# A change to a kernel

A Trainium2 kernel in Tile. Each change is traced through the code before it is run; then its result is given, and at the end why.

## The inputs

From the reference program:

~~~python
kernel_name = 'mk_adj_ffn_d1_adj_512_3b07e3'
def setup_inputs(seed: int = 0):
    np.random.seed(seed)
    _w = jnp.asarray
    def _rec_inputs():
        import jax
        import jax.numpy as jnp
        _gk = jax.random.key(seed)
        x = -0.0005207 + 1.001 * jax.random.normal(jax.random.fold_in(_gk, 1), (4096, 512), jnp.float32)
        _w = (1.0 + jnp.arange(4096, dtype=jnp.float32)) ** -0.5
        _w = _w / _w.mean()
        _pij = jnp.clip(0.00390625 * _w[:, None] * _w[None, :], 0.0, 1.0)
        _a = jax.random.uniform(jax.random.fold_in(_gk, 2), (4096, 4096)) < _pij
        _af = _a.astype(jnp.float32)
        adj = _af
        return x, adj
    x, adj = _rec_inputs()
    def _L0_gnn_setup():
        import jax, jax.numpy as jnp
        import numpy as np
        N = 4096
        INPUT_DIM = 512
        KEY_DIM = 64
        OUT_DIM = 512
        N_HEADS = 8
        IDENTITY_BIAS = 0.01
        MASK_VAL = 1e+16
        def _xavier(key, shape, gain=np.sqrt(2.0)):
            std = gain * np.sqrt(2.0 / (shape[-2] + shape[-1]))
            return jax.random.normal(key, shape, dtype=jnp.float32) * np.float32(std)
        key = jax.random.key(seed)
        kx, ka, kk, kq, kv, ko = jax.random.split(key, 6)
        node_matrix = jax.random.normal(kx, (N, INPUT_DIM), dtype=jnp.float32)
        adjacency_matrix = jax.random.bernoulli(ka, 0.01, (N, N)).astype(jnp.float32)
        Wks = _xavier(kk, (N_HEADS, INPUT_DIM, KEY_DIM))
        Wqs = _xavier(kq, (N_HEADS, INPUT_DIM, KEY_DIM))
        Wvs = _xavier(kv, (N_HEADS, INPUT_DIM, KEY_DIM))
        Wo = _xavier(ko, (N_HEADS, KEY_DIM, OUT_DIM))
        return {'node_matrix': node_matrix, 'adjacency_matrix': adjacency_matrix, 'Wks': Wks, 'Wqs': Wqs, 'Wvs': Wvs, 'Wo': Wo}
    _L0_gnn_all = _L0_gnn_setup()
    _L0_gnn_in = {k: v for k, v in _L0_gnn_all.items() if k in ('Wks', 'Wqs', 'Wvs', 'Wo', )}
    del _L0_gnn_all
    def _L0_ffn_setup():
        import jax, jax.numpy as jnp
        import numpy as np
        B, T, D = (4, 2048, 512)
        E, H, K = (8, 512, 2)
        key = jax.random.key(seed)
        ks = jax.random.split(key, 8)
        s_in = 1.0 / np.sqrt(D)
        s_h = 1.0 / np.sqrt(H)
        return {'x': jax.random.normal(ks[0], (B, T, D), dtype=jnp.float32), 'Wg': jax.random.uniform(ks[1], (D, E), jnp.float32, -s_in, s_in), 'bg': jax.random.uniform(ks[2], (E,), jnp.float32, -s_in, s_in), 'W1': jax.random.uniform(ks[3], (E, D, H), jnp.float32, -s_in, s_in), 'b1': jax.random.uniform(ks[4], (E, H), jnp.float32, -s_in, s_in), 'W2': jax.random.uniform(ks[5], (E, H, H), jnp.float32, -s_h, s_h), 'b2': jax.random.uniform(ks[6], (E, H), jnp.float32, -s_h, s_h)}
    _L0_ffn_all = _L0_ffn_setup()
    _L0_ffn_in = {k: v for k, v in _L0_ffn_all.items() if k in ('Wg', 'bg', 'W1', 'b1', 'W2', 'b2', )}
    del _L0_ffn_all
    return {
        "x": x,
        "adj": adj,
        "L0_gnn_Wks": _L0_gnn_in["Wks"],
        "L0_gnn_Wqs": _L0_gnn_in["Wqs"],
        "L0_gnn_Wvs": _L0_gnn_in["Wvs"],
        "L0_gnn_Wo": _L0_gnn_in["Wo"],
        "L0_ffn_Wg": _L0_ffn_in["Wg"],
        "L0_ffn_bg": _L0_ffn_in["bg"],
        "L0_ffn_W1": _L0_ffn_in["W1"],
        "L0_ffn_b1": _L0_ffn_in["b1"],
        "L0_ffn_W2": _L0_ffn_in["W2"],
        "L0_ffn_b2": _L0_ffn_in["b2"],
    }
~~~

## The kernel

This version passes the check below. Parts that the changes do not touch are left out, as marked.

~~~python
from contextlib import ExitStack
import concourse.bass as bass
import concourse.tile as tile
from concourse import mybir
from concourse.bass import ts
from concourse.masks import make_identity
from concourse._compat import with_exitstack
F32 = mybir.dt.float32
BF16 = mybir.dt.bfloat16
I32 = mybir.dt.int32
U16 = mybir.dt.uint16
AF = mybir.ActivationFunctionType
ALU = mybir.AluOpType
AX = mybir.AxisListType
PSUM = bass.MemoryType.PSUM
DRAM = bass.MemoryType.DRAM
P = 128
# ... lines 18 to 21 left out
ROOM = [
# ... lines 23 to 29 left out
def kernel_body(
# ... lines 31 to 33 left out
    adj: bass.AP,
# ... lines 35 to 41 left out
    b1: bass.AP,
# ... lines 43 to 45 left out
):
    nc = tc.nc
    dram = ctx.enter_context(tc.tile_pool(name="dram", bufs=1, space=DRAM))
    flag_d = dram.tile([1, 1], I32, name="flag_d")
    fast(tc, dram, flag_d, x, adj, Wks, Wqs, Wvs, Wo, Wg, bg, W1, b1, W2, b2, out)
    with tc.tile_pool(name="flag", bufs=1) as fp:
        flag = fp.tile([1, 1], I32, name="flag")
        nc.sync.dma_start(out=flag, in_=flag_d)
        bad = nc.values_load(
            flag[:, 0:1], min_val=0, max_val=1,
            skip_runtime_bounds_check_because="a sum of comparisons, at most 1",
        )
    with tc.If(bad > 0):
        general(tc, x, adj, Wks, Wqs, Wvs, Wo, Wg, bg, W1, b1, W2, b2, out)
def fast(tc, dram, flag_d, x, adj, Wks, Wqs, Wvs, Wo, Wg, bg, W1, b1, W2, b2, out):
    with ExitStack() as ctx:
        _fast(ctx, tc, dram, flag_d, x, adj, Wks, Wqs, Wvs, Wo, Wg, bg, W1, b1, W2, b2, out)
def _fast(ctx, tc, dram, flag_d, x, adj, Wks, Wqs, Wvs, Wo, Wg, bg, W1, b1, W2, b2, out):
    nc = tc.nc
    N, D = x.shape
    H, _, KD = Wks.shape
    E, _, HID = W1.shape
    DC = D // P
    HC = HID // P
    NT = N // P
    TB = 512
    TPB = TB // P
    NP = H * KD // P
# ... lines 74 to 80 stand in the diff
    R = N + P
    NB = (2 * N + E * (P - 1)) // P
    W = D + 4
    ctx.enter_context(tc.manual_schedule())
    kv_d = dram.tile([N + 1, KVW], I32, name="kv_d")
    q_d = dram.tile([P, NP, N], F32, name="q_d")
    xs_d = dram.tile([E * R + P, W], F32, name="xs_d")
    const = ctx.enter_context(tc.tile_pool(name="const", bufs=1))
    ident = const.tile([P, P], F32, name="ident")
    make_identity(nc, ident)
    eye = const.tile([P, P], F32, name="eye")
    nc.vector.tensor_scalar_mul(eye, ident, float(EYE_EXTRA))
    eps = const.tile([P, 1], F32, name="eps")
    nc.vector.memset(eps, EPS)
    bits = const.tile([P, NW, 16], U16, name="bits")
# ... lines 96 to 99 left out
    nc.gpsimd.affine_select(
        out=below, in_=below, pattern=[[1, P]], compare_op=ALU.is_gt, fill=0.0,
# ... lines 102 to 105 left out
    own_words = const.tile([P, NT, NW], U16, name="own_words")
    idx = []
    for i in range(NT):
        idx.append(const.tile([P, sum(ROOM[i])], I32, name=f"idx{i}"))
    over = const.tile([P, NT], F32, name="over")
    sums = const.tile([P, NT, H], F32, name="sums")
    wg = const.tile([P, DC, E], F32, name="wg")
    bg_sb = const.tile([P, E], F32, name="bg_sb")
    count = const.tile([P, E], BF16, name="count")
    nc.vector.memset(count, 0.0)
    start_e = const.tile([P, E], F32, name="start_e")
    nc.gpsimd.iota(start_e, pattern=[[R, E]], base=0, channel_multiplier=0,
                   allow_small_or_imprecise_dtypes=True)
    before = const.tile([P, E, E], F32, name="before")
    nc.vector.memset(before, 0.0)
    for e in range(1, E):
        nc.vector.memset(before[:, e, :e], 1.0)
    blank = const.tile([P, W], F32, name="blank")
# ... lines 124 to 168 stand in the diff
        cls = lp.tile([P, GL, 3, NT], BF16, tag="cls", name=f"cls_{g}")
        nc.vector.tensor_mul(cls[:, :, 1], ind[:, :, 0], ind[:, :, 1])
        nc.vector.tensor_sub(cls[:, :, 0], ind[:, :, 0], cls[:, :, 1])
        nc.vector.tensor_sub(cls[:, :, 2], ind[:, :, 1], cls[:, :, 1])
        C = GL * 3 * NT
        pre = psp.tile([P, GL, 3, NT], F32, tag=ptag, name=f"pre_{g}")
        tot = psp.tile([P, GL, 3, NT], F32, tag=ptag, name=f"tot_{g}")
        flat = cls.rearrange("p t c b -> p (t c b)")
        nc.tensor.matmul(tot.rearrange("p t c b -> p (t c b)"), ones, flat, start=True, stop=True)
        nc.tensor.matmul(pre.rearrange("p t c b -> p (t c b)"), below, flat, start=True, stop=True)
        scan = lp.tile([P, GL, 3, NT], F32, tag="scan", name=f"scan_{g}")
        nc.vector.tensor_tensor_scan(
            scan.rearrange("p t c b -> p (t c b)"), keep, tot.rearrange("p t c b -> p (t c b)"),
            initial=0.0, op0=ALU.mult, op1=ALU.add,
        )
        num = lp.tile([P, GL, 3], F32, tag="num", name=f"num_{g}")
        nc.vector.tensor_copy(num, scan[:, :, :, NT - 1])
        nc.vector.tensor_sub(scan, scan, tot)
        rank = lp.tile([P, GL, 3, NT], F32, tag="rank", name=f"rank_{g}")
        nc.vector.tensor_add(rank, scan, pre)
        room = rooms[g]
        spill = lp.tile([P, GL, 2], F32, tag="spill", name=f"spill_{g}")
        nc.vector.tensor_sub(spill, num[:, :, 0:3:2], room[:, :, 0:3:2])
        nc.vector.tensor_scalar_max(spill, spill, 0.0)
        need = lp.tile([P, GL, 2], F32, tag="need", name=f"need_{g}")
        nc.vector.tensor_add(need[:, :, 0], num[:, :, 1], spill[:, :, 0])
        nc.vector.tensor_add(need[:, :, 1], need[:, :, 0], spill[:, :, 1])
        nc.vector.tensor_tensor(
            over[:, t0 : t0 + GL], need[:, :, 1], room[:, :, 1], op=ALU.is_gt
        )
        shift = lp.tile([P, GL, 2], F32, tag="shift", name=f"shift_{g}")
# ... lines 200 to 202 left out
        base = lp.tile([P, GL], F32, tag="base", name=f"base_{g}")
        nc.vector.tensor_add(base, room[:, :, 0], room[:, :, 1])
        place = lp.tile([P, GL, NT], F32, tag="place", name=f"place_{g}")
        part = lp.tile([P, GL, NT], F32, tag="part", name=f"part_{g}")
        past = lp.tile([P, GL, NT], F32, tag="past", name=f"past_{g}")
        def wide(a):
            return a.unsqueeze(2).to_broadcast(F)
# ... lines 210 to 216 left out
            nc.vector.tensor_scalar_sub(past, past, BIG)
            dst = place if c == 0 else part
            nc.vector.tensor_mul(dst, past, cls[:, :, c])
        nc.vector.tensor_add(place, place, part)
        nc.vector.tensor_add(past, rank[:, :, 1], wide(room[:, :, 0]))
        nc.vector.tensor_scalar_sub(past, past, BIG)
        nc.vector.tensor_mul(past, past, cls[:, :, 1])
        nc.vector.tensor_add(place, place, past)
        whole = lp.tile([P, GL, NT], I32, tag="whole", name=f"whole_{g}")
        nc.vector.tensor_scalar_add(whole, place, BIG)
        low = lp.tile([P, GL, NT], I32, tag="low", name=f"low_{g}")
# ... lines 228 to 236 stand in the diff
    slot_p = [None] * NT
# ... lines 238 to 244 stand in the diff
        nc.gpsimd.iota(iota_s, pattern=[[1, 32]], base=0, channel_multiplier=0,
                       allow_small_or_imprecise_dtypes=True)
        key1 = lists_pool.tile([P, 1], F32, name="key1")
# ... lines 248 to 255 stand in the diff
        rooms = []
        for g in range(NT // GL):
            rm = lp.tile([P, GL, 3], F32, name=f"room{g}")
            for t in range(GL):
                for c in range(3):
                    nc.gpsimd.memset(rm[:, t, c : c + 1], float(P * ROOM[g * GL + t][c]))
            rooms.append(rm)
        wp = s1.enter_context(tc.tile_pool(name="wqkv", bufs=1))
        adjp = s1.enter_context(tc.tile_pool(name="adj", bufs=4))
        work = s1.enter_context(tc.tile_pool(name="p1", bufs=2))
        block = s1.enter_context(tc.tile_pool(name="p1b", bufs=1))
        ps_t = s1.enter_context(tc.tile_pool(name="ps1t", bufs=1, space=PSUM))
        ps_m = s1.enter_context(tc.tile_pool(name="ps1m", bufs=3, space=PSUM))
        ps_w = s1.enter_context(tc.tile_pool(name="ps1w", bufs=2, space=PSUM))
        ps_l = s1.enter_context(tc.tile_pool(name="ps1l", bufs=2, space=PSUM))
        words = wp.tile([P, NT, NT, NW], U16, name="words")
        wpat = wp.tile([P, P], F32, name="wpat")
# ... lines 273 to 283 stand in the diff
        zero = wp.tile([1, KVW], I32, name="zero")
        nc.gpsimd.memset(zero, 0)
        nc.gpsimd.dma_start(out=kv_d[0:1, :], in_=zero)
        xts, ats, xns = {}, {}, {}
# ... lines 288 to 298 stand in the diff
        for n, src in (("k", Wks), ("v", Wvs), ("q", Wqs)):
            w[n] = wp.tile([P, DC, H, KD], F32, name=f"w{n}")
            for c in range(DC):
                nc.scalar.dma_start(
                    out=w[n][:, c], in_=src[:, ts(c, P), :].rearrange("h p k -> p h k")
                )
            w[n] = w[n].rearrange("p c h k -> p c (h k)")
        load_x(1)
        load_a(0)
        load_a(1)
        xTs = {}
        def norm(i):
            xt = xts.pop(i)
            stats = work.tile([P, nc.vector.BN_STATS_DIM], F32, tag="stats", name=f"st_{i}")
            nc.vector.bn_stats(stats, xt)
            mv = work.tile([P, nc.vector.BN_AGGR_DIM], F32, tag="mv", name=f"mv_{i}")
            nc.vector.bn_aggr(mv, stats)
            rstd = work.tile([P, 1], F32, tag="rstd", name=f"rstd_{i}")
            nc.scalar.activation(rstd, mv[:, 1:2], AF.Sqrt, bias=eps)
            nc.vector.reciprocal(rstd, rstd)
            xns[i] = work.tile([P, D], F32, tag="xn", name=f"xn_{i}")
            nc.vector.tensor_scalar(
                xns[i], xt, mv[:, 0:1], rstd, op0=ALU.subtract, op1=ALU.mult
            )
        def turn_x(i):
            b, t = divmod(i, TPB)
            xn = xns.pop(i)
            pt = ps_t.tile([P, DC, P], F32, tag="pt", name=f"pt_{i}")
            for c in range(DC):
                nc.tensor.transpose(pt[:, c, :], xn[:, ts(c, P)], ident)
            if t == 0:
# ... lines 330 to 377 stand in the diff
        for i in range(NT):
# ... lines 379 to 385 stand in the diff
                nc.scalar.dma_start(out=wg, in_=Wg.rearrange("(c p) e -> p c e", p=P))
                nc.scalar.dma_start(out=bg_sb, in_=bg.partition_broadcast(P))
                nc.scalar.dma_start(out=xs_d[E * R : E * R + P, :], in_=blank)
# ... lines 389 to 398 stand in the diff
            for c in range(DC):
                nc.tensor.matmul(
                    pk, xT[:, c, ts(t, P)], w["k"][:, c, :], start=(c == 0), stop=(c == DC - 1)
                )
            for c in range(DC):
# ... lines 404 to 416 stand in the diff
                    pq = ps_m.tile([P, TB], F32, tag="mm", name=f"pq_{b}_{p}")
                    for c in range(DC):
                        nc.tensor.matmul(
                            pq, w["q"][:, c, ts(p, P)], xT[:, c, :],
                            start=(c == 0), stop=(c == DC - 1),
# ... lines 422 to 428 stand in the diff
    xs_ = {}
    scatters = []
    with ExitStack() as s2:
        ps_m = s2.enter_context(tc.tile_pool(name="ps_m", bufs=2, space=PSUM))
        ps_o = s2.enter_context(tc.tile_pool(name="ps_o", bufs=2, space=PSUM))
        small = s2.enter_context(tc.tile_pool(name="small", bufs=2, side="right"))
        mid = s2.enter_context(tc.tile_pool(name="mid", bufs=1, side="right"))
        s3 = ExitStack()
        ps_s = s3.enter_context(tc.tile_pool(name="ps_s", bufs=3, space=PSUM))
        ps_k = s3.enter_context(tc.tile_pool(name="ps_k", bufs=1, space=PSUM))
        kvp = s3.enter_context(tc.tile_pool(name="kvp", bufs=9))
        step = s3.enter_context(tc.tile_pool(name="step", bufs=3))
        qp = s3.enter_context(tc.tile_pool(name="qp", bufs=1))
# ... lines 442 to 447 left out
        for i in range(NT):
            ta, tm, tb = ROOM[i]
# ... lines 450 to 452 left out
            while a_ or b_:
                if a_:
                    order.append(a_.pop(0))
                if b_:
                    order.append(b_.pop(0))
            for k, (kind, at) in enumerate(order):
                s = len(steps)
                steps.append(dict(i=i, kind=kind, at=at, k=k, last=k == len(order) - 1))
                for u in range(2 if kind in ("own", "mid") else 1):
                    units.append((s, u))
        first_unit, last_unit = {}, {}
        for n, (s, u) in enumerate(units):
# ... lines 465 to 467 left out
        for s, st in enumerate(steps):
# ... lines 469 to 473 left out
        for n, (s, u) in enumerate(units):
            unit_at.setdefault(s, n)
        later = {}
        def at(n, job):
            later.setdefault(n, []).append(job)
        def gather(s):
            st = steps[s]
            g = kvp.tile([P, KVW], I32, tag="kv", name=f"kv_{s}")
            i = st["i"]
            if st["kind"] == "own":
                nc.sync.dma_start(
                    out=g[:, : 2 * HD], in_=kv_d[1 + i * P : 1 + (i + 1) * P, : 2 * HD]
                )
            else:
                nc.gpsimd.indirect_dma_start(
                    out=g, out_offset=None, in_=kv_d,
                    in_offset=bass.IndirectOffsetOnAxis(
                        ap=idx[i][:, st["at"] : st["at"] + 1], axis=0
# ... lines 492 to 494 left out
            st["wv"] = g[:, 2 * HD :].bitcast(U16)
        def load_q(i):
            q = qzs[i % NQB]
            nc.sync.dma_start(out=q[:KD, :, 0], in_=q_d[:KD, :, ts(i, P)])
            nc.sync.dma_start(out=q[KD:, :, 1], in_=q_d[KD:, :, ts(i, P)])
            xs_[i] = mid.tile([P, W], F32, tag="x", bufs=8, name=f"x_{i}")
            nc.sync.dma_start(out=xs_[i][:, :D], in_=x[ts(i, P), :])
        def turn(s):
            st = steps[s]
            g, i = st["kv"], st["i"]
            pk = ps_k.tile([P, NP, P], F32, tag="k", name=f"pkT_{s}")
            for p in range(NP):
                nc.tensor.transpose(pk[:, p, :], g[:, ts(p, P)], ident)
            kT = step.tile([P, NP, P], F32, tag="kT", name=f"kT_{s}")
            nc.scalar.copy(kT, pk)
            st["kT"] = kT
            if st["kind"] == "own":
                wv, bv = own_words[:, i, :], bits
            else:
                wv = st["wv"][:, i * NW : (i + 1) * NW]
                bv = bits
                if st["kind"] == "a":
                    wv, bv = wv[:, : NW // 2], bits[:, : NW // 2]
                elif st["kind"] == "b":
                    wv, bv = wv[:, NW // 2 :], bits[:, NW // 2 :]
            nw = bv.shape[1]
            t = step.tile([P, NW, 16], U16, tag="t", bufs=4, name=f"t_{s}")
            nc.vector.tensor_tensor(
                t[:, :nw], wv.unsqueeze(2).to_broadcast([P, nw, 16]), bv, op=ALU.bitwise_and
            )
            st["t"] = t[:, :nw].rearrange("p w k -> p (w k)")
            if st["kind"] == "own":
                m = step.tile([P, P], F32, tag="m", bufs=2, name=f"m_{s}")
                nc.vector.scalar_tensor_tensor(
                    m, st["t"], 0.0, eye, op0=ALU.is_gt, op1=ALU.add
# ... lines 530 to 532 left out
        def scores(n):
# ... lines 534 to 537 left out
            ps = ps_s.tile([P, HD], F32, tag="s", name=f"ps_{n}")
            full = kind in ("own", "mid")
            if full:
                for k in range(2):
                    p = 2 * u + k
                    nc.tensor.matmul(
                        ps[:, k * 2 * P : (k + 1) * 2 * P], st["kT"][:, p, :],
                        qz[:, p].rearrange("p a q -> p (a q)"), start=True, stop=True,
                    )
            else:
                h0 = 0 if kind == "a" else HALF
                for p in range(NP):
                    nc.tensor.matmul(
                        ps[:, p * P : (p + 1) * P], st["kT"][:, p, :],
                        qz[:, p, :, h0 : h0 + HALF], start=True, stop=True,
                    )
            e = step.tile([P, HD], F32, tag="e", bufs=2, name=f"e_{n}")
            nc.scalar.activation(e, ps, AF.Exp)
            pr = step.tile([P, HD], F32, tag="pr", bufs=4, name=f"pr_{n}")
            nq = P if full else HALF
            nh = HD // nq
            shape = [P, nh, nq]
            e3, p3 = e.rearrange("p (h q) -> p h q", q=nq), pr.rearrange("p (h q) -> p h q", q=nq)
            if kind == "own":
                nc.vector.tensor_mul(p3, e3, st["m"].unsqueeze(1).to_broadcast(shape))
            else:
                nc.vector.scalar_tensor_tensor(
                    p3, st["t"].unsqueeze(1).to_broadcast(shape), 0.0, e3,
                    op0=ALU.is_gt, op1=ALU.mult,
# ... lines 567 to 580 left out
            else:
                h0 = 0 if kind == "a" else HALF
                nc.vector.tensor_add(
                    acc[:, :, h0 : h0 + HALF], acc[:, :, h0 : h0 + HALF], p3
                )
        def values(n):
# ... lines 587 to 593 left out
            nq = P if full else HALF
            h0 = HALF if kind == "b" else 0
            heads = range(4 * u, 4 * u + 4) if full else range(H)
            for k, h in enumerate(heads):
                p, hd = divmod(h, 2)
                nc.tensor.matmul(
                    o[hd * KD : (hd + 1) * KD, p, h0 : h0 + nq],
                    g[:, HD + h * KD : HD + (h + 1) * KD],
# ... lines 602 to 605 left out
        groups = [list(range(g, g + 4)) for g in range(0, NT - 4, 4)] + [
            [NT - 4, NT - 3], [NT - 2], [NT - 1]
        ]
        group_of = {i: g for g, m in enumerate(groups) for i in m}
        gst = {}
        def end_of(i, n):
            hold = {}
            def copy_o():
                o = mid.tile([P, NP, P], F32, tag="osb", name=f"osb_{i}")
                nc.scalar.copy(o, os_[i])
                hold["o"] = o
            def flip(k):
                pt = ps_m.tile([P, 4, P], F32, tag="m", name=f"paT_{i}_{k}")
                for h in range(4):
                    nc.tensor.transpose(pt[:, h, :], accs[i][:, 4 * k + h, :], ident)
                nc.vector.tensor_reduce(
                    sums[:, i, 4 * k : 4 * k + 4], pt, axis=AX.X, op=ALU.add
                )
            def spread():
# ... lines 625 to 627 left out
                nc.scalar.copy(rb, r.unsqueeze(2).to_broadcast([P, H, KD]))
                hold["rb"] = rb.rearrange("p h k -> p (h k)")
            def scale():
                pr = ps_m.tile([P, NP, P], F32, tag="m", name=f"prT_{i}")
                for p in range(NP):
                    nc.tensor.transpose(pr[:, p, :], hold["rb"][:, ts(p, P)], ident)
                on = mid.tile([P, NP, P], F32, tag="on", name=f"on_{i}")
                nc.vector.tensor_mul(on, hold["o"], pr)
                hold["on"] = on
            def project(c):
                if c == 0:
                    hold["py"] = ps_m.tile([P, D], F32, tag="m", name=f"py_{i}")
                nc.tensor.matmul(
                    hold["py"], hold["on"][:, c, :], wo[:, c, :],
                    start=(c == 0), stop=(c == NP - 1),
                )
            def residual():
# ... lines 645 to 647 left out
                nc.vector.tensor_add(xi, xi, hold["py"])
                nc.sync.dma_start(out=out[ts(i, P), :], in_=xi)
# ... lines 650 to 666 left out
        def route(g, n):
            m = groups[g]
            G = len(m)
            hold = {}
            def root():
# ... lines 672 to 692 left out
                hold["l"] = small.tile([P, 4, E], F32, tag="l", name=f"l_{g}")
# ... lines 694 to 701 left out
            def flip(k):
                i = m[k]
                pt = ps_m.tile([P, DC, P], F32, tag="m", name=f"px_{i}")
# ... lines 705 to 727 left out
                    same = small.tile([P, E, E], F32, tag="same", name=f"same_{g}_{k}")
# ... lines 729 to 734 left out
            def place():
# ... lines 736 to 738 left out
                upto = small_tile("upto", [5, E], BF16)
# ... lines 740 to 751 left out
            def pick():
                r, l, pl = hold["rank"][:, :G], hold["l"][:, :G], hold["place"][:, :G]
                top = small_tile("top", [2, 4])
                slot = small_tile("slot", [2, 4])
                for j in range(2):
                    is_j = small_tile(f"is{j}", [4, E])
                    nc.vector.tensor_single_scalar(is_j[:, :G], r, float(j), op=ALU.is_equal)
                    got = small_tile(f"got{j}", [4, E])
# ... lines 760 to 815 left out
        U, S = len(units), len(steps)
# ... lines 817 to 862 left out
        nc.tensor.matmul(pn, ones, count, start=True, stop=True)
# ... lines 864 to 892 left out
        nc.vector.tensor_reduce(tiles_e, more, axis=AX.X, op=ALU.add)
        none = tail.tile([P, E], F32, name="none")
        nc.vector.memset(none, 0.0)
        upto = tail.tile([P, E], F32, name="upto_e")
        nc.vector.tensor_tensor_scan(
            upto, tiles_e, none, initial=0.0, op0=ALU.add, op1=ALU.add
# ... lines 899 to 908 left out
        nc.vector.tensor_reduce(expert, past, axis=AX.X, op=ALU.add)
        nc.vector.tensor_mul(past, past, tiles_e.unsqueeze(1).to_broadcast([P, NB, E]))
        first = tail.tile([P, NB], F32, name="first")
        nc.vector.tensor_reduce(first, past, axis=AX.X, op=ALU.add)
# ... lines 913 to 939 left out
    with ExitStack() as s4:
        work = s4.enter_context(tc.tile_pool(name="p4", bufs=2))
        bbp = s4.enter_context(tc.tile_pool(name="bb", bufs=1, side="right"))
        ps_x = s4.enter_context(tc.tile_pool(name="ps_x", bufs=2, space=PSUM))
        ps_h = s4.enter_context(tc.tile_pool(name="ps_h", bufs=2, space=PSUM))
        ps_t = s4.enter_context(tc.tile_pool(name="ps_t", bufs=2, space=PSUM))
# ... lines 946 to 952 left out
        rows, es, xTs, hs, hTs = {}, {}, {}, {}, {}
# ... lines 954 to 961 left out
        def turn(b):
            pt = ps_x.tile([P, DC, P], F32, tag="x", name=f"pt_e{b}")
# ... lines 964 to 983 left out
        def turn_hidden(b):
            pt = ps_t.tile([P, HC, P], F32, tag="t", name=f"pht_{b}")
# ... lines 986 to 1027 left out
def general(ctx, tc, x, adj, Wks, Wqs, Wvs, Wo, Wg, bg, W1, b1, W2, b2, out):
    nc = tc.nc
    N, D = x.shape
    H, _, KD = Wks.shape
    E, _, HID = W1.shape
    DC = D // P
    HC = HID // P
    NT = N // P
    TB = 512
    NTB = N // TB
    TPB = TB // P
    NP = H * KD // P
    QW = 1024
    NQ = N // QW
    GT = 4
    NG = NT // GT
    const = ctx.enter_context(tc.tile_pool(name="const", bufs=1))
    dram = ctx.enter_context(tc.tile_pool(name="dram", bufs=1, space=DRAM))
    ident = const.tile([P, P], F32, name="ident")
# ... lines 1047 to 1065 left out
    def transposed(psum, dst, src, name):
        pt = psum.tile([P, DC, P], F32, tag="pt", name=f"pt_{name}")
# ... lines 1068 to 1070 left out
    with tc.tile_pool(name="kv", bufs=1) as kv:
        kT = kv.tile([P, NP, N], F32, name="kT")
        v = kv.tile([P, NT, H * KD], F32, name="v")
        with tc.tile_pool(name="wqkv", bufs=1) as wp, tc.tile_pool(
            name="p1", bufs=3
        ) as work, tc.tile_pool(name="p1b", bufs=2) as block, tc.tile_pool(
            name="ps1t", bufs=2, space=PSUM
        ) as ps_t, tc.tile_pool(name="ps1", bufs=4, space=PSUM) as ps:
# ... lines 1079 to 1086 left out
            for b in range(NTB):
# ... lines 1088 to 1095 left out
                for p in range(NP):
                    pk = ps.tile([P, TB], F32, tag="mm", name=f"pk_{b}_{p}")
# ... lines 1098 to 1119 left out
        with tc.tile_pool(name="wo", bufs=1) as wop, tc.tile_pool(
            name="adj", bufs=NQ + 1
        ) as adjp, tc.tile_pool(name="sc", bufs=2 * NQ) as scp, tc.tile_pool(
            name="pT", bufs=3
        ) as pTp, tc.tile_pool(name="p2", bufs=2) as work, tc.tile_pool(
            name="p2o", bufs=1
        ) as single, tc.tile_pool(name="small", bufs=3) as small, tc.tile_pool(
            name="ps_s", bufs=2, space=PSUM
        ) as ps_s, tc.tile_pool(name="ps_t", bufs=2, space=PSUM) as ps_t, tc.tile_pool(
            name="ps_o", bufs=1, space=PSUM
        ) as ps_o, tc.tile_pool(name="ps_e", bufs=1, space=PSUM) as ps_e:
# ... lines 1131 to 1134 left out
            q_in, x_in, bias, rinv, po = {}, {}, {}, {}, {}
# ... lines 1136 to 1142 left out
                    a = adjp.tile([P, QW], F32, tag="adj", name=f"adj_{i}_{j}")
# ... lines 1144 to 1188 left out
            def values(i, h, s):
                if h == 0:
                    po[i] = ps_o.tile([P, H, KD], F32, tag="o", name=f"po_{i}")
                def flip(g):
                    pt = ps_t.tile([P, GT, P], F32, tag="t", name=f"pt_{i}_{h}_{g}")
# ... lines 1194 to 1218 left out
            def project(i, o):
                xt = x_in.pop(i)
                pt = ps_e.tile([P, NP, P], F32, tag="e", name=f"poT_{i}")
# ... lines 1222 to 1235 left out
            done = None
            for n, (i, h) in enumerate(items):
# ... lines 1238 to 1240 left out
                if done is not None:
                    project(*done)
                    done = None
                values(i, h, s)
                if h == H - 1:
                    done = (i, normalize(i))
# ... lines 1247 to 1250 left out
    W = D + 2
    xs_d = dram.tile([E * R + P, W], F32, name="xs_d")
    with tc.tile_pool(name="wffn", bufs=1) as wp, tc.tile_pool(name="route", bufs=1) as rp:
# ... lines 1254 to 1273 left out
        before = rp.tile([P, E, E], F32, name="before")
# ... lines 1275 to 1277 left out
        count = rp.tile([P, E], BF16, name="count")
# ... lines 1279 to 1286 left out
        with tc.tile_pool(name="p3", bufs=3) as work, tc.tile_pool(
            name="p3s", bufs=3
        ) as small, tc.tile_pool(name="ps3t", bufs=2, space=PSUM) as ps_t, tc.tile_pool(
            name="ps3", bufs=2, space=PSUM
        ) as ps, tc.tile_pool(name="ps3p", bufs=2, space=PSUM) as ps_p:
            for i in range(NT):
# ... lines 1293 to 1295 left out
                rows = [work.tile([P, W], F32, tag=f"row{k}", name=f"row{k}_{i}") for k in range(2)]
# ... lines 1297 to 1313 left out
                same = small.tile([P, E, E], F32, tag="same", name=f"same_{i}")
# ... lines 1315 to 1328 left out
                slot = small.tile([P, 2], F32, tag="slot", name=f"slot_{i}")
                for k in range(2):
                    is_k = small.tile([P, E], F32, tag=f"is{k}", name=f"is{k}_{i}")
                    nc.vector.tensor_single_scalar(is_k, rank, float(k), op=ALU.is_equal)
                    got = small.tile([P, E], F32, tag=f"got{k}", name=f"got{k}_{i}")
# ... lines 1334 to 1337 left out
                    got = small.tile([P, E], F32, tag=f"at{k}", name=f"at{k}_{i}")
# ... lines 1339 to 1375 left out
            upto = rp.tile([P, E], F32, name="upto")
            nc.vector.tensor_tensor_scan(
                upto, tiles_e, none, initial=0.0, op0=ALU.add, op1=ALU.add
# ... lines 1379 to 1415 left out
        with tc.tile_pool(name="p4", bufs=2) as work, tc.tile_pool(
            name="ps_x", bufs=2, space=PSUM
        ) as ps_x, tc.tile_pool(name="ps_h", bufs=2, space=PSUM) as ps_h, tc.tile_pool(
            name="ps_t", bufs=2, space=PSUM
        ) as ps_t, tc.tile_pool(name="ps_y", bufs=2, space=PSUM) as ps_y:
            rows, es, xTs, bs, hs, hTs = {}, {}, {}, {}, {}, {}
# ... lines 1422 to 1451 left out
            def turn_hidden(b):
                pt = ps_t.tile([P, HC, P], F32, tag="t", name=f"pht_{b}")
# ... lines 1454 to 1495 left out
def kernel(**inputs):
# ... lines 1497 to 1503 left out
    for name in _INS:
        a = _np.ascontiguousarray(inputs[name])
        arrays[f"in_{name}_dram"] = a
        args.append(
            nc.dram_tensor(
# ... lines 1509 to 1511 left out
    for i, (shape, dtype) in enumerate(_OUTS):
        dt = _mybir.dt.from_np(_np.dtype(dtype))
        args.append(nc.dram_tensor(f"out_{i}_dram", shape, dt, kind="ExternalOutput").ap())
# ... lines 1515 to 1518 left out
~~~

## The check

Each version is built for the chip and then run in the instruction-level simulator with its race detector on. The run must end, and the outputs must be finite and agree with the reference within bounds. A version can fail by a data race, a semaphore race, a deadlock, NaN or inf, wrong values, a read of memory that it has not written, or a refusal by the build. The simulator fills memory that was never written with NaN and refuses most reads of bytes that still belong to an earlier tile. Tile gives a tile its slot at its first write; tiles of one tag take their slots in the order in which the code first writes them, while other ready work may be reordered; a deadlock over slots is found when the kernel is built.

## Change 1, to the kernel above

~~~diff
--- before.py
+++ after.py
@@ -74,7 +74,8 @@
     HD = H * KD
     NW = P // 16
     GL = 4
-    CW = NW + 2
+    CW = 32
+    CH = 1024
     KVW = 2 * HD + NT * NW // 2
     BIG = 4096.0
     HALF = P // 2
@@ -124,45 +125,52 @@
     nc.vector.memset(blank, 0.0)
     nc.gpsimd.iota(blank[:, D : D + 1].bitcast(I32), pattern=[[0, 1]], base=N,
                    channel_multiplier=1)
-    def queue_lists(i, ohp, rp, psp, ptag):
-        T = sum(ROOM[i])
-        hold = {}
-        def rows():
-            eq = rp.tile([P, NT, T], BF16, tag="eq", name=f"eq_{i}")
+    class Lists:
+        def __init__(self, i):
+            self.i = i
+            self.ohs = {}
+        def rows(self):
+            i, T = self.i, sum(ROOM[self.i])
+            eq = rrp.tile([P, NT, T], BF16, tag="eq", name=f"eq_{i}")
             nc.vector.tensor_tensor(
                 eq, slot_s[i].unsqueeze(2).to_broadcast([P, NT, T]),
                 iota_s[:, :T].unsqueeze(1).to_broadcast([P, NT, T]), op=ALU.is_equal,
             )
-            r = rp.tile([P, 2, NT, T], BF16, tag="r", name=f"r_{i}")
-            nc.vector.tensor_scalar_mul(r[:, 0], eq, key1)
+            self.r = rs_[i % 2]
+            nc.vector.tensor_scalar_mul(self.r[:, :, 0, :T], eq, key1)
             nc.vector.tensor_mul(
-                r[:, 1], eq, iota_s[:, :NT].unsqueeze(2).to_broadcast([P, NT, T])
+                self.r[:, :, 1, :T], eq, iota_s[:, :NT].unsqueeze(2).to_broadcast([P, NT, T])
             )
-            hold["r"] = r
-            hold["ps"] = psp.tile([P, 2, T], F32, tag=ptag, name=f"pidx_{i}")
-        def blocks(b0, b1):
+            if T < sum(ROOM[max(i - 2, 0)]):
+                U = sum(ROOM[max(i - 2, 0)])
+                nc.gpsimd.memset(self.r[:, :, :, T:U], 0.0)
+        def signs(self, b0, b1):
             for b in range(b0, b1):
-                oh = ohp.tile([P, P], BF16, tag="oh", name=f"oh_{i}_{b}")
-                nc.vector.tensor_single_scalar(
-                    oh, iota_p, slot_p[i][:, b : b + 1], op=ALU.is_equal
-                )
+                oh = ohp.tile([P, P], BF16, tag="oh", name=f"oh_{self.i}_{b}")
+                nc.scalar.activation(
+                    oh, iota_p, AF.Sign, bias=slot_p[self.i][:, b : b + 1], scale=1.0
+                )
+                self.ohs[b] = oh
+        def count(self):
+            self.ps = ps_l.tile([2 * 32, P], F32, tag="l", name=f"pidx_{self.i}")
+            for b in range(NT):
                 nc.tensor.matmul(
-                    hold["ps"], oh, hold["r"][:, :, b, :], start=(b == 0), stop=(b == NT - 1)
-                )
-        def done():
-            lo = rp.tile([P, T], F32, tag="lo", name=f"lo_{i}")
-            nc.scalar.copy(lo, hold["ps"][:, 0])
-            key = rp.tile([P, T], F32, tag="key", name=f"key_{i}")
-            nc.vector.scalar_tensor_tensor(
-                key, hold["ps"][:, 1], float(P), lo, op0=ALU.mult, op1=ALU.add
-            )
-            nc.vector.tensor_scalar_min(idx[i], key, float(N))
-        jobs = [rows]
-        step = 8
-        for b0 in range(0, NT, step):
-            jobs.append(lambda b0=b0: blocks(b0, b0 + step))
-        jobs.append(done)
-        return jobs
+                    self.ps, self.r[:, b].rearrange("p a t -> p (a t)"), self.ohs.pop(b),
+                    start=(b == 0), stop=(b == NT - 1),
+                )
+        def differ(self):
+            i = self.i
+            o = rrp.tile([2 * 32, P], F32, tag="so", name=f"so_{i}")
+            nc.scalar.copy(o, self.ps)
+            d = rrp.tile([2 * 32, P], F32, tag="sd", name=f"sd_{i}")
+            nc.vector.tensor_sub(d[:, 1:], o[:, 1:], o[:, : P - 1])
+            nc.vector.tensor_add(d[:, 0:1], o[:, 0:1], o[:, P - 1 :])
+            self.d = d
+        def finish(self):
+            i, T = self.i, sum(ROOM[self.i])
+            pk = ps_l.tile([P, 32], F32, tag="l", name=f"pkey_{i}")
+            nc.tensor.matmul(pk, self.d, pick_keys, start=True, stop=True)
+            nc.vector.tensor_scalar_min(idx[i], pk[:, :T], float(N))
     def places(g, ind, lp, psp, ptag):
         t0 = g * GL
         F = [P, GL, NT]
@@ -228,9 +236,9 @@
         nc.vector.tensor_single_scalar(low, whole, P - 1, op=ALU.bitwise_and)
         high = lp.tile([P, GL, NT], I32, tag="high", name=f"high_{g}")
         nc.vector.tensor_single_scalar(high, whole, 7, op=ALU.logical_shift_right)
-        sp = lp.tile([P, GL, NT], F32, tag="sp", name=f"sp_{g}")
-        nc.vector.tensor_copy(sp, low)
-        ss = lp.tile([P, GL, NT], BF16, tag="ss", name=f"ss_{g}")
+        sp = lp.tile([P, GL, NT], F32, tag="sp", bufs=2, name=f"sp_{g}")
+        nc.vector.tensor_scalar(sp, low, -1.0, 0.5, op0=ALU.mult, op1=ALU.add)
+        ss = lp.tile([P, GL, NT], BF16, tag="ss", bufs=2, name=f"ss_{g}")
         nc.vector.tensor_copy(ss, high)
         for t in range(GL):
             slot_p[t0 + t], slot_s[t0 + t] = sp[:, t], ss[:, t]
@@ -238,7 +246,7 @@
     slot_s = [None] * NT
     with ExitStack() as s1:
         lists_pool = s1.enter_context(tc.tile_pool(name="lists", bufs=1))
-        iota_p = lists_pool.tile([P, P], BF16, name="iota_p")
+        iota_p = lists_pool.tile([P, P], F32, name="iota_p")
         nc.gpsimd.iota(iota_p, pattern=[[1, P]], base=0, channel_multiplier=0,
                        allow_small_or_imprecise_dtypes=True)
         iota_s = lists_pool.tile([P, 32], BF16, name="iota_s")
@@ -248,8 +256,14 @@
         nc.gpsimd.iota(key1, pattern=[[0, 1]], base=1, channel_multiplier=1,
                        allow_small_or_imprecise_dtypes=True)
         lp = s1.enter_context(tc.tile_pool(name="places", bufs=1))
-        ohp = s1.enter_context(tc.tile_pool(name="oh", bufs=6))
+        ohp = s1.enter_context(tc.tile_pool(name="oh", bufs=48))
         rrp = s1.enter_context(tc.tile_pool(name="rr", bufs=1))
+        rs_ = [rrp.tile([P, NT, 2, 32], BF16, name=f"rs{k}") for k in range(2)]
+        for r in rs_:
+            nc.gpsimd.memset(r, 0.0)
+        pick_keys = rrp.tile([2 * 32, 32], F32, name="pick_keys")
+        nc.vector.tensor_scalar_mul(pick_keys[:32], ident[:32, :32], 0.5)
+        nc.vector.tensor_scalar_mul(pick_keys[32:], ident[32:64, 32:64], 0.5 * P)
         keep = lp.tile([P, GL * 3 * NT], BF16, name="keep")
         nc.vector.memset(keep, 1.0)
         nc.vector.memset(keep.rearrange("p (a b) -> p a b", b=NT)[:, :, 0:1], 0.0)
@@ -273,11 +287,13 @@
         nc.vector.tensor_copy(wpat, bits.rearrange("p w k -> p (w k)"))
         nc.vector.tensor_mul(wpat, wpat, ident)
         pw_f = wp.tile([P, CW], F32, name="pw_f")
+        nc.vector.memset(pw_f, 0.0)
         nc.vector.tensor_reduce(
             pw_f[:, :NW], wpat.rearrange("p (w k) -> p w k", k=16), axis=AX.X, op=ALU.add
         )
         nc.vector.tensor_reduce(
-            pw_f[:, NW:], ident.rearrange("p (w k) -> p w k", k=HALF), axis=AX.X, op=ALU.add
+            pw_f[:, NW : NW + 2], ident.rearrange("p (w k) -> p w k", k=HALF), axis=AX.X,
+            op=ALU.add,
         )
         pw = wp.tile([P, CW], BF16, name="pw")
         nc.vector.tensor_copy(pw, pw_f)
@@ -288,11 +304,16 @@
         def load_x(i):
             xts[i] = work.tile([P, D], F32, tag="xt", bufs=3, name=f"xt_{i}")
             nc.sync.dma_start(out=xts[i], in_=x[ts(i, P), :])
-        def load_a(i):
-            ats[i] = adjp.tile([P, N], F32, tag="adj", name=f"adj_{i}")
-            for k in range(2):
+        NC = N // CH
+        NCHUNK = NT // GL * NC
+        def load_a(k):
+            g, c = divmod(k, NC)
+            ats[k] = adjp.tile([P, GL, CH], F32, tag="adj", name=f"adj_{k}")
+            for h in range(2):
+                t0 = g * GL + 2 * h
                 nc.sync.dma_start(
-                    out=ats[i][:, ts(k, N // 2)], in_=adj[ts(i, P), ts(k, N // 2)]
+                    out=ats[k][:, 2 * h : 2 * h + 2],
+                    in_=adj[t0 * P : (t0 + 2) * P, ts(c, CH)].rearrange("(t q) k -> q t k", q=P),
                 )
         load_x(0)
         w = {}
@@ -330,48 +351,70 @@
                 xTs[b] = block.tile([P, DC, TB], F32, tag="xT", bufs=2, name=f"xT_{b}")
             nc.scalar.copy(xTs[b][:, :, ts(t, P)], pt)
         inds = {}
-        list_jobs = []
-        def run_jobs(k):
-            for _ in range(k):
-                if list_jobs:
-                    list_jobs.pop(0)()
-        def masks(i):
-            a = ats.pop(i)
-            nc.vector.tensor_max(a[:, ts(i, P)], a[:, ts(i, P)], ident)
+        wst = {}
+        waiting = []
+        def masks(k):
+            g, c = divmod(k, NC)
+            a = ats.pop(k)
+            if c == g * GL * P // CH:
+                for t in range(GL):
+                    k0 = (g * GL + t) * P - c * CH
+                    nc.vector.tensor_max(a[:, t, k0 : k0 + P], a[:, t, k0 : k0 + P], ident)
             view = a.bitcast(BF16)
-            pwd = ps_w.tile([P, NT, CW], F32, tag="w", name=f"pwd_{i}")
-            for j in range(NT):
-                nc.tensor.matmul(
-                    pwd[:, j, :], view[:, 2 * j * P + 1 : 2 * (j + 1) * P : 2], pw,
-                    start=True, stop=True,
-                )
-            return pwd
-        def keep_masks(i, pwd):
-            nc.vector.tensor_copy(words[:, :, i, :], pwd[:, :, :NW])
-            g, r = divmod(i, GL)
-            if r == 0:
+            for h in range(CH // 512):
+                pwd = ps_w.tile([P, 512], F32, tag="w", name=f"pwd_{k}_{h}")
+                for t in range(GL):
+                    nc.tensor.matmul(
+                        pwd[32 * t : 32 * t + CW, :], pw,
+                        view[:, t, 2 * h * 512 + 1 : 2 * (h + 1) * 512 : 2],
+                        start=True, stop=True,
+                    )
+                ws = work.tile([P, 512], F32, tag="ws", bufs=3, name=f"ws_{k}_{h}")
+                nc.scalar.copy(ws, pwd)
+                wst[k, h] = ws
+        def turn_masks(k):
+            g, c = divmod(k, NC)
+            if c == 0:
                 inds[g] = lp.tile([P, GL, 2, NT], BF16, tag="ind", bufs=2, name=f"ind_{g}")
-            nc.vector.tensor_single_scalar(
-                inds[g][:, r].rearrange("p h b -> p b h"), pwd[:, :, NW:], 0.0, op=ALU.is_gt
-            )
-            nc.vector.memset(inds[g][:, r, :, i : i + 1], 0.0)
-            nc.vector.tensor_copy(own_words[:, i, :], words[:, i, i, :])
-            if r == GL - 1:
-                run_jobs(len(list_jobs))
+            for h in range(CH // 512):
+                ws = wst.pop((k, h))
+                pt = ps_w.tile([P, 4, GL, 32], F32, tag="w", name=f"pwt_{k}_{h}")
+                for m in range(4):
+                    nc.tensor.transpose(
+                        pt[:, m].rearrange("p t w -> p (t w)"), ws[:, ts(m, P)], ident
+                    )
+                b0 = (c * CH + h * 512) // P
+                nc.vector.tensor_copy(
+                    words[:, b0 : b0 + 4, g * GL : (g + 1) * GL, :], pt[:, :, :, :NW]
+                )
+                nc.vector.tensor_single_scalar(
+                    inds[g][:, :, :, b0 : b0 + 4].rearrange("p t h b -> p b t h"),
+                    pt[:, :, :, NW : NW + 2], 0.0, op=ALU.is_gt,
+                )
+            if c == NC - 1:
+                for t in range(GL):
+                    i = g * GL + t
+                    nc.vector.memset(inds[g][:, t, :, i : i + 1], 0.0)
+                o0 = g * GL * (NT + 1)
+                nc.vector.tensor_copy(
+                    own_words[:, g * GL : (g + 1) * GL, :],
+                    words.rearrange("p b i w -> p (b i) w")[
+                        :, o0 : o0 + (GL - 1) * (NT + 1) + 1 : NT + 1, :
+                    ],
+                )
                 places(g, inds[g], lp, ps_l, "l")
-                for k in range(GL):
-                    list_jobs.extend(queue_lists(g * GL + k, ohp, rrp, ps_l, "l"))
-            if i == NT // 2 - 1 or i == NT - 1:
-                h0 = 0 if i < NT // 2 else NT // 2
-                nc.sync.dma_start(
-                    out=kv_d[1:, 2 * HD + h0 * NW // 2 : 2 * HD + (h0 + NT // 2) * NW // 2]
-                    .rearrange("(b p) w -> p b w", p=P),
-                    in_=words.rearrange("p b i w -> p b (i w)")[
-                        :, :, h0 * NW : (h0 + NT // 2) * NW
-                    ].bitcast(I32),
-                )
+                waiting.extend(Lists(g * GL + t) for t in range(GL))
+                if g % 4 == 3:
+                    h0 = g // 4 * (NT // 2)
+                    nc.sync.dma_start(
+                        out=kv_d[1:, 2 * HD + h0 * NW // 2 : 2 * HD + (h0 + NT // 2) * NW // 2]
+                        .rearrange("(b p) w -> p b w", p=P),
+                        in_=words.rearrange("p b i w -> p b (i w)")[
+                            :, :, h0 * NW : (h0 + NT // 2) * NW
+                        ].bitcast(I32),
+                    )
         LEAD = 4
-        upto = [0] + [min(NT, -(-(i + 1) * NT // (NT - LEAD))) for i in range(NT)]
+        upto = [0] + [min(NCHUNK, -(-(i + 1) * NCHUNK // (NT - LEAD))) for i in range(NT)]
         loaded = 2
         norm(0)
         turn_x(0)
@@ -379,7 +422,7 @@
             b, t = divmod(i, TPB)
             if i + 2 < NT:
                 load_x(i + 2)
-            while loaded < min(NT, upto[i + 1] + 2):
+            while loaded < min(NCHUNK, upto[i + 1] + 2):
                 load_a(loaded)
                 loaded += 1
             if i == 2:
@@ -389,10 +432,14 @@
                 nc.scalar.dma_start(out=out[N : N + P, :], in_=blank[:, :D])
             if i + 1 < NT:
                 norm(i + 1)
-            got = [(k, masks(k)) for k in range(upto[i], upto[i + 1])]
-            run_jobs(4)
-            for k, pwd in got:
-                keep_masks(k, pwd)
+            chunks = list(range(upto[i], upto[i + 1]))
+            todo = [waiting.pop(0) for _ in range(min(len(waiting), 2 if len(waiting) > 3 else 1))]
+            for k in chunks[:1]:
+                masks(k)
+            for l in todo:
+                l.rows()
+            for l in todo[:1]:
+                l.signs(0, 8)
             xT = xTs[b]
             pk = ps_m.tile([P, HD], F32, tag="mm", name=f"pk_{i}")
             pv = ps_m.tile([P, HD], F32, tag="mm", name=f"pv_{i}")
@@ -404,13 +451,24 @@
                 nc.tensor.matmul(
                     pv, xT[:, c, ts(t, P)], w["v"][:, c, :], start=(c == 0), stop=(c == DC - 1)
                 )
+            for l in todo[:1]:
+                l.signs(8, 16)
             if i + 1 < NT:
                 turn_x(i + 1)
+            for k in chunks[:1]:
+                turn_masks(k)
             kvr = work.tile([P, 2 * HD], F32, tag="kvr", name=f"kvr_{i}")
             nc.scalar.copy(kvr[:, :HD], pk)
             nc.vector.tensor_copy(kvr[:, HD:], pv)
             nc.sync.dma_start(out=kv_d[1 + i * P : 1 + (i + 1) * P, : 2 * HD], in_=kvr.bitcast(I32))
-            run_jobs(3)
+            for k in chunks[1:]:
+                masks(k)
+                turn_masks(k)
+            for n, l in enumerate(todo):
+                l.signs(16 if n == 0 else 0, NT)
+                l.count()
+            for l in todo:
+                l.differ()
             if t == TPB - 1:
                 qT = block.tile([P, NP, TB], F32, tag="qT", name=f"qT_{b}")
                 for p in range(NP):
@@ -422,7 +480,14 @@
                         )
                     nc.scalar.mul(qT[:, p, :], pq, KD ** -0.5)
                 nc.sync.dma_start(out=q_d[:, :, ts(b, TB)], in_=qT)
-        run_jobs(len(list_jobs))
+            for l in todo:
+                l.finish()
+        for l in waiting:
+            l.rows()
+            l.signs(0, NT)
+            l.count()
+            l.differ()
+            l.finish()
     tail = ctx.enter_context(tc.tile_pool(name="tail", bufs=1))
     wff = ctx.enter_context(tc.tile_pool(name="wff", bufs=1))
     w1 = wff.tile([P, E, DC, HID], F32, name="w1")
~~~

### Trace

1. Hunks in order.
 - `CW` goes from 10 to 32, and `CH = 1024` is new.
 - `queue_lists` becomes `class Lists`: tags `eq`, `so`, `sd` (pool `rr`), `oh`, and `pidx`/`pkey` on the `ps_l` tag "l".
 - `places`: `sp` holds 0.5 − low; `sp` and `ss` get two buffers.
 - Pools: `iota_p` becomes F32, `oh` has 48 buffers; `rs_` (two tiles) and `pick_keys` are new. `pw_f` is zeroed first.
 - `load_a` loads four row tiles by 1024 columns.
 - `masks`/`turn_masks` use the weights as the stationary operand, then transpose through `ws`.
 - The main loop and the drain at its end are reordered.

2. Chunk numbers. `NC = 4` and `NCHUNK = 8*4 = 32`, equal to the old count of adjacency tiles. A tile is 4*1024*4 = 16 KiB, as before. `upto` is ceil(8i/7): 0, 2, 3, 4, 5, 6, 7, 8, 10. Trip 0 has chunks 0 and 1, trip 2 has chunk 3, trip 6 has chunk 7, trip 27 has chunk 31. Does `load_a` ever need a slot whose reader comes later? The highest load in trip i is `upto[i+1]+1`; its slot's former owner is at most `upto[i+1]-3`, which is below `upto[i]`. Four buffers suffice.

3. Mask matmul. `pwd[32 * t : 32 * t + CW, :]` takes `pw` [128, 32] and 512 moving columns from odd bf16 halves: 1, 3, ..., 1023 for h=0. The output is 32 partitions by 512 fp32, one bank. Do four `start=True` groups in a bank clear one another? The Trainium skill's PSUM page limits the clearing to the written 32-partition quadrants, and each t has its own. Offsets 0/32/64/96 are legal column positions, and all 128 partitions are written before `nc.scalar.copy(ws, pwd)`.

4. Diagonal. `c == g * GL * P // CH`: g=0 gives c=0 and k0 = 0..384; g=1 gives c=0 and k0 = 512..896; g=7 gives c=3 and k0 = 512..896. Every slice stays inside 1024 columns.

5. `turn_masks`. A transpose of `ws[:, ts(m, P)]` yields [column, (t w)] into `pt` of 4*4*32 fp32 = 2048 bytes, one bank. The copy to `words[:, b0:b0+4, 4g:4g+4, :]` matches `pt[:, :, :, :NW]` in shape and meaning. Columns 8 and 9 feed `inds` with axes b, t, h. Words reach 65535, exact in fp32. `own_words` takes flat indices 33*i: g=0 gives 0, 33, 66, 99; g=7 starts at 924 and its slice ends at 1024, the size of the axis. All four c chunks precede that read. The words DMA fires at g=3 (h0=0) and g=7 (h0=16).

6. Arithmetic of `Lists`. `oh` is sign(s − low + 0.5), never zero: +1 where s ≥ low, else −1. `S(s) − S(s−1)` is twice the sum at low = s; column 0 uses S(0)+S(127), also twice the sum at low = 0. `pick_keys` multiplies by 0.5 and 0.5*128, so pk[s,t] is lo + 128*block. The integers (keys to 128, blocks to 31) are exact in bf16, and the sums are exact in fp32. An unused slot gives 0, the zero row of `kv_d`.

7. Could unwritten columns become NaN through the contraction over 64 rows? Both `rs_` tiles are wholly zeroed by `nc.gpsimd.memset(r, 0.0)`, and stale columns beyond T are finite and meet zero weights for t < T. `pick_keys` is written in both halves, with equal start partitions in source and destination.

8. Work schedule. Group 0 ends in trip 2, leaving `waiting` = 4. Trip 3 takes 2, trip 4 takes 1, trip 5 takes 1. Group 1 arrives in trip 6; trips 7, 8, 9 take 2, 1, 1. Group 2 arrives in trip 9, in the middle of the last list of group 1. That list still reads `sp_1` after `sp_2` is written; `sp_2` takes the slot of `sp_0`, whose readers ended in trip 5. Group 7 arrives in trip 27 and trips 28 to 30 empty it, so the final drain has nothing to do.

9. `oh` slots. The first list uses 32, and `count` is emitted before the second list's 32. The second list's 17th tile waits for matmuls already emitted, so 48 buffers do not lock. `rs_[i % 2]` alternates, and list i+2 comes after `count` of list i.

10. PSUM: 1+3+2+2 = 8 banks. Tag "l" in trip 3 has `pidx_0`, `pidx_1`, `pkey_0`, `pkey_1`; the first two are freed by the copies in `differ`, emitted before `finish`. Tag "w": each `pwd` is freed by its copy before the `pt` tiles need the slots.

11. Tag `sd` has one buffer. In trip 3 the order is `differ(0)`, `differ(1)`, `finish(0)`, `finish(1)`. `sd_1` is first written by the subtraction in `differ(1)`, but `sd_0` is last read by `nc.tensor.matmul(pk, self.d, pick_keys, ...)`, emitted later. Is it a cycle? VectorE waits at `differ(1)` for that matmul. On TensorE, ahead of it, stand `count(1)` and, as t=3, the `pq` matmuls. `count(1)` needs rows and signs issued earlier. The `pq` slots are freed by `kvr` copies before `differ` and by `nc.scalar.mul`. ScalarE needs `so_0` freed, which follows the two VectorE operations of `differ(0)`, already past. `pkey_0` needs `pidx_0` freed by a ScalarE copy. Nothing on that path needs the VectorE operations of `differ(1)`, so engine by engine there is a stall and no cycle. Only a builder that requires every release ahead in program order, across engines, would refuse; `tc.manual_schedule()` makes that a residual doubt. The stated rule lets other ready work proceed.

12. SBUF in bytes at the peak in `s1`: const about 10100 (T at most 32), lists 608, places 10944, oh 12288, rr 11392, wqkv pool 46272, adj 65536, p1 24768, p1b 24576. The sum is about 206484 against about 208 KiB. Const lines left out could add to it, but the ones named are counted; about 6 KiB remains.

13. Operands: `AF.Sign` takes a [P,1] F32 bias; GpSimd memsets touch SBUF only; the VectorE operations read at most one PSUM tensor; `pk` is read by VectorE. All are legal. Closure names (`rrp`, `ps_l`, `ohp`, `rs_`) are bound before the first call, and method `count` does not shadow the tile `count`.

14. Weighing. Indices, values, PSUM regions and slot orders close. The riskiest new access is the write of `sd_1` before the last read of `sd_0`; it closes because `finish(0)` on TensorE depends on nothing that VectorE does from the subtraction in `differ(1)` on. If that is wrong, a deadlock over the slot at build is the failure; the next doubt is space. The forecast is a pass, with that doubt kept.

Verdict before the run: it passes the check (chance of passing: 63 in 100).

### Result

The version passed the check. It also gave the right result on a Trainium2 chip.

## Why change 1 passed

A near version deadlocked:

~~~text
DeadlockException: Deadlock detected!
Tile pidx_30_6409 (needed by I-6410, InstMatmult from kernel.py::157) is waiting for a slot of tag 'l' of pool 'ps1l' (bufs=2); all of that tag's slots are held by pidx_28_6247, pidx_29_6328.
[cut]
~~~

From that version to this one:

~~~diff
--- before.py
+++ after.py
@@ -434,9 +434,10 @@
                 norm(i + 1)
             chunks = list(range(upto[i], upto[i + 1]))
-            todo = [waiting.pop(0) for _ in range(min(len(waiting), 1 if i < NT - 1 else 99))]
+            todo = [waiting.pop(0) for _ in range(min(len(waiting), 2 if len(waiting) > 3 else 1))]
             for k in chunks[:1]:
                 masks(k)
             for l in todo:
                 l.rows()
+            for l in todo[:1]:
                 l.signs(0, 8)
             xT = xTs[b]
@@ -465,5 +466,5 @@
                 turn_masks(k)
             for n, l in enumerate(todo):
-                l.signs(16 if n == 0 else 8, NT)
+                l.signs(16 if n == 0 else 0, NT)
                 l.count()
             for l in todo:
@@ -482,4 +483,10 @@
             for l in todo:
                 l.finish()
+        for l in waiting:
+            l.rows()
+            l.signs(0, NT)
+            l.count()
+            l.differ()
+            l.finish()
     tail = ctx.enter_context(tc.tile_pool(name="tail", bufs=1))
     wff = ctx.enter_context(tc.tile_pool(name="wff", bufs=1))
~~~

The easiest place to break is tag "l" of `ps1l`, with two slots. In a trip every `l.count()` opens a `pidx` tile, and only the later `differ` loop frees it, by `nc.scalar.copy(o, self.ps)`. With at most two lists counted per trip, no count waits for a copy that the same trip writes after it. The line `min(len(waiting), 2 if len(waiting) > 3 else 1)` keeps that bound: each group of four goes 2, 1, 1, the last in trips 28, 29 and 30.

The near version took one list per trip and `99` in the last. One per trip from trip 3 to 30 covers lists 0 to 27, so trip 31 held 28, 29, 30 and 31. `pidx_28` and `pidx_29` filled both slots, and the first matmul of `pidx_30` waited, as the message says.

Their freeing copies come after all four counts. Likely the cycle closes on ScalarE: the signs of list 31 run before those copies, and with list 30's 32 `oh` tiles held, 48 slots leave 16, so the 17th needs the count of list 30.

The rule is from the code and the message: under `tc.manual_schedule()`, where a trip opens more tiles of a tag than it has slots before the frees, nothing ahead of a needed free on its engine may depend on the tile that waits. Tag `sd`, with two tiles on one slot in trip 3, meets this and passes. The drain loop finishes each list before the next count; here it is empty.

The trace in hindsight. The forecast was right. Steps 8 and 10 decided it: step 8 recounts to two, one, one per group with an empty drain, and step 10 has both `pidx` tiles freed before the `pkey` tiles. The trace ranked `sd_1` above the `pidx` bound; its ordering in step 11 recounts correctly. The result settles two open doubts: the builder accepts `sd_1` being written ahead, in the code, of the last read of `sd_0`, since that read is on TensorE and waits on nothing behind that write on VectorE; and the space, summed at 206484 bytes, fits. The const figure in step 12 cannot be recounted in full, since `ROOM` and some const lines are left out.

To carry over. When a change batches work items in a loop that opens one PSUM tile each and frees them only in a later loop, count the items in every trip, the last included, against that tag's slots.
